# Moving the first feed-forward weight's magnitude scan from VectorE to ScalarE, and rescheduling the feed-forward bias and scale set-up in chunk 0

A Trainium2 kernel in raw Bass, reviewed for correctness before it was run.

## The reference

~~~python
import numpy as np
import jax
import jax.numpy as jnp
def _softmax(x, axis=-1):
    return jax.nn.softmax(x, axis=axis)
def _gelu(x):
    return jax.nn.gelu(x, approximate=True)
def _silu(x):
    return jax.nn.silu(x)
def _sigmoid(x):
    return jax.nn.sigmoid(x)
def _layernorm(x, axis=-1, eps=1e-05):
    m = jnp.mean(x, axis=axis, keepdims=True)
    v = jnp.var(x, axis=axis, keepdims=True)
    return (x - m) / jnp.sqrt(v + eps)
def _scatter_add(tgt, idx, src, axis=0):
    return tgt.at[idx].add(src)
def _segment_sum(src, seg, n):
    return jax.ops.segment_sum(src, seg, n)
kernel_name = 'mk_xattn_seq_d1_seqx_r2_0a49e6'
def setup_inputs(seed: int=0):
    np.random.seed(seed)
    _w = jnp.asarray
    def _rec_inputs():
        import jax
        import jax.numpy as jnp
        _rk = jax.random.key(seed)
        x = -0.0005207 + 1.001 * jax.random.normal(jax.random.fold_in(_rk, 1), (8, 1024, 512), jnp.float32)
        _lenS = 1024 - jax.random.randint(jax.random.fold_in(_rk, 7), (8,), 0, max(1, 1024 // 4) + 1, jnp.int32)
        _lenS2 = 64 - jax.random.randint(jax.random.fold_in(_rk, 8), (8,), 0, max(1, 64 // 4) + 1, jnp.int32)
        _ctx_1024P = jax.random.normal(jax.random.fold_in(_rk, 11), (8, 16, 512), jnp.float32)
        _ctx_1024c = jax.random.dirichlet(jax.random.fold_in(_rk, 511), 0.3 * jnp.ones((16,), jnp.float32), (8, 64))
        _ctx_1024t = jnp.einsum('bsk,bkd->bsd', _ctx_1024c, _ctx_1024P)
        _ctx_1024t = _ctx_1024t * jax.lax.rsqrt(jnp.mean(jnp.square(_ctx_1024t)) + 1e-12) * 0.953939
        ctx_1024 = 4.13588e-05 + 0.999923 * (_ctx_1024t + 0.3 * jax.random.normal(jax.random.fold_in(_rk, 611), (8, 64, 512), jnp.float32))
        return (x, ctx_1024)
    x, ctx_1024 = _rec_inputs()
    def _L0_xattn_setup():
        import jax, jax.numpy as jnp
        import numpy as np
        B, S, R, D, H, FF = (2, 512, 4, 512, 16, 2048)
        HD = D // H
        NEG_INF = jnp.float32(-jnp.inf)
        def _layer_norm(x, g, b, eps=1e-05):
            m = jnp.mean(x, axis=-1, keepdims=True)
            v = jnp.mean((x - m) ** 2, axis=-1, keepdims=True)
            return (x - m) * jax.lax.rsqrt(v + eps) * g + b
        def _forward(query, context, wq, wk, wv, bq, bk, bv, wo, bo, ln1_g, ln1_b, ln2_g, ln2_b, w1, b1, w2, b2):
            Bq, Sq, Dm = query.shape
            Sc = context.shape[1]
            hd = Dm // H
            q = _layer_norm(query, ln1_g, ln1_b)
            qh = (q @ wq + bq).reshape(Bq, Sq, H, hd)
            kh = (context @ wk + bk).reshape(Bq, Sc, H, hd)
            vh = (context @ wv + bv).reshape(Bq, Sc, H, hd)
            scale = 1.0 / jnp.sqrt(jnp.float32(hd))
            scores = jnp.einsum('bqhd,bkhd->bhqk', qh, kh) * scale
            pos_in_block = jnp.arange(Sc) % Sq
            allowed = pos_in_block[None, :] <= jnp.arange(Sq)[:, None]
            scores = jnp.where(allowed[None, None, :, :], scores, NEG_INF)
            probs = jax.nn.softmax(scores, axis=-1)
            o = jnp.einsum('bhqk,bkhd->bqhd', probs, vh).reshape(Bq, Sq, Dm)
            attn_out = o @ wo + bo
            x = query + attn_out
            h = _layer_norm(x, ln2_g, ln2_b)
            ff = jax.nn.gelu(h @ w1 + b1, approximate=False) @ w2 + b2
            return x + ff
        key = jax.random.key(seed)
        ks = jax.random.split(key, 10)
        sc = 0.02
        return {'query': jax.random.normal(ks[0], (B, S, D), dtype=jnp.float32), 'context': jax.random.normal(ks[1], (B, S * R, D), dtype=jnp.float32), 'wq': jax.random.normal(ks[2], (D, D), dtype=jnp.float32) * sc, 'wk': jax.random.normal(ks[3], (D, D), dtype=jnp.float32) * sc, 'wv': jax.random.normal(ks[4], (D, D), dtype=jnp.float32) * sc, 'bq': jnp.zeros((D,), jnp.float32), 'bk': jnp.zeros((D,), jnp.float32), 'bv': jnp.zeros((D,), jnp.float32), 'wo': jax.random.normal(ks[5], (D, D), dtype=jnp.float32) * sc, 'bo': jnp.zeros((D,), jnp.float32), 'ln1_g': jnp.ones((D,), jnp.float32), 'ln1_b': jnp.zeros((D,), jnp.float32), 'ln2_g': jnp.ones((D,), jnp.float32), 'ln2_b': jnp.zeros((D,), jnp.float32), 'w1': jax.random.normal(ks[6], (D, FF), dtype=jnp.float32) * sc, 'b1': jnp.zeros((FF,), jnp.float32), 'w2': jax.random.normal(ks[7], (FF, D), dtype=jnp.float32) * sc, 'b2': jnp.zeros((D,), jnp.float32)}
    _L0_xattn_all = _L0_xattn_setup()
    _L0_xattn_in = {k: v for k, v in _L0_xattn_all.items() if k in ('wq', 'wk', 'wv', 'bq', 'bk', 'bv', 'wo', 'bo', 'ln1_g', 'ln1_b', 'ln2_g', 'ln2_b', 'w1', 'b1', 'w2', 'b2')}
    del _L0_xattn_all
    return {'x': x, 'ctx_1024': ctx_1024, 'L0_xattn_wq': _L0_xattn_in['wq'], 'L0_xattn_wk': _L0_xattn_in['wk'], 'L0_xattn_wv': _L0_xattn_in['wv'], 'L0_xattn_bq': _L0_xattn_in['bq'], 'L0_xattn_bk': _L0_xattn_in['bk'], 'L0_xattn_bv': _L0_xattn_in['bv'], 'L0_xattn_wo': _L0_xattn_in['wo'], 'L0_xattn_bo': _L0_xattn_in['bo'], 'L0_xattn_ln1_g': _L0_xattn_in['ln1_g'], 'L0_xattn_ln1_b': _L0_xattn_in['ln1_b'], 'L0_xattn_ln2_g': _L0_xattn_in['ln2_g'], 'L0_xattn_ln2_b': _L0_xattn_in['ln2_b'], 'L0_xattn_w1': _L0_xattn_in['w1'], 'L0_xattn_b1': _L0_xattn_in['b1'], 'L0_xattn_w2': _L0_xattn_in['w2'], 'L0_xattn_b2': _L0_xattn_in['b2']}
def reference(x, ctx_1024, L0_xattn_wq, L0_xattn_wk, L0_xattn_wv, L0_xattn_bq, L0_xattn_bk, L0_xattn_bv, L0_xattn_wo, L0_xattn_bo, L0_xattn_ln1_g, L0_xattn_ln1_b, L0_xattn_ln2_g, L0_xattn_ln2_b, L0_xattn_w1, L0_xattn_b1, L0_xattn_w2, L0_xattn_b2):
    import jax
    import jax.numpy as jnp
    def _L0_xattn_ref(query, context, wq, wk, wv, bq, bk, bv, wo, bo, ln1_g, ln1_b, ln2_g, ln2_b, w1, b1, w2, b2):
        import jax, jax.numpy as jnp
        import numpy as np
        B, S, R, D, H, FF = (2, 512, 4, 512, 16, 2048)
        HD = D // H
        NEG_INF = jnp.float32(-jnp.inf)
        def _layer_norm(x, g, b, eps=1e-05):
            m = jnp.mean(x, axis=-1, keepdims=True)
            v = jnp.mean((x - m) ** 2, axis=-1, keepdims=True)
            return (x - m) * jax.lax.rsqrt(v + eps) * g + b
        def _forward(query, context, wq, wk, wv, bq, bk, bv, wo, bo, ln1_g, ln1_b, ln2_g, ln2_b, w1, b1, w2, b2):
            Bq, Sq, Dm = query.shape
            Sc = context.shape[1]
            hd = Dm // H
            q = _layer_norm(query, ln1_g, ln1_b)
            qh = (q @ wq + bq).reshape(Bq, Sq, H, hd)
            kh = (context @ wk + bk).reshape(Bq, Sc, H, hd)
            vh = (context @ wv + bv).reshape(Bq, Sc, H, hd)
            scale = 1.0 / jnp.sqrt(jnp.float32(hd))
            scores = jnp.einsum('bqhd,bkhd->bhqk', qh, kh) * scale
            pos_in_block = jnp.arange(Sc) % Sq
            allowed = pos_in_block[None, :] <= jnp.arange(Sq)[:, None]
            scores = jnp.where(allowed[None, None, :, :], scores, NEG_INF)
            probs = jax.nn.softmax(scores, axis=-1)
            o = jnp.einsum('bhqk,bkhd->bqhd', probs, vh).reshape(Bq, Sq, Dm)
            attn_out = o @ wo + bo
            x = query + attn_out
            h = _layer_norm(x, ln2_g, ln2_b)
            ff = jax.nn.gelu(h @ w1 + b1, approximate=False) @ w2 + b2
            return x + ff
        return _forward(query, context, wq, wk, wv, bq, bk, bv, wo, bo, ln1_g, ln1_b, ln2_g, ln2_b, w1, b1, w2, b2)
    x = _L0_xattn_ref(x, ctx_1024, L0_xattn_wq, L0_xattn_wk, L0_xattn_wv, L0_xattn_bq, L0_xattn_bk, L0_xattn_bv, L0_xattn_wo, L0_xattn_bo, L0_xattn_ln1_g, L0_xattn_ln1_b, L0_xattn_ln2_g, L0_xattn_ln2_b, L0_xattn_w1, L0_xattn_b1, L0_xattn_w2, L0_xattn_b2)
    return x
_drawn_inputs = setup_inputs
def setup_inputs(seed=0):
    import zlib
    import numpy as np
    out = dict(_drawn_inputs(seed))
    spreads = {'L0_xattn_bq': (0.0, 0.8),
     'L0_xattn_bk': (0.0, 0.8),
     'L0_xattn_bv': (0.0, 0.1),
     'L0_xattn_bo': (0.0, 0.1),
     'L0_xattn_ln1_g': (1.0, 0.6),
     'L0_xattn_ln1_b': (0.0, 0.8),
     'L0_xattn_ln2_g': (1.0, 0.2),
     'L0_xattn_ln2_b': (0.0, 0.342),
     'L0_xattn_b1': (0.0, 0.1),
     'L0_xattn_b2': (0.0, 0.1)}
    factors = {'L0_xattn_wq': 6.651, 'L0_xattn_wk': 6.537}
    for name, (base, spread) in spreads.items():
        noise = np.random.default_rng([zlib.crc32(name.encode()), seed]).standard_normal(out[name].shape)
        drawn = base * np.exp(spread * noise) if base else spread * noise
        out[name] = jnp.asarray(drawn.astype(out[name].dtype))
    for name, factor in factors.items():
        out[name] = (out[name] * factor).astype(out[name].dtype)
    return out
~~~

## The kernel before

This version passed the check below.

Parts that the change does not touch are left out, as marked.

~~~python
from contextlib import ExitStack
import numpy as np
import concourse.bass as bass
from concourse import mybir
F32 = mybir.dt.float32
F16 = mybir.dt.float16
BF16 = mybir.dt.bfloat16
I32 = mybir.dt.int32
ALU = mybir.AluOpType
ACT = mybir.ActivationFunctionType
AX_X = mybir.AxisListType.X
AX_XY = mybir.AxisListType.XY
P = 128
D = 512
KT = D // P
HEADS = 16
HD = D // HEADS
GH = P // HD
BATCH = 8
SQ = 1024
SC = 64
NCTX = BATCH * SC
FF = 2048
NJ = FF // P
CHUNK = 512
TT = CHUNK // P
HALF = CHUNK // 2
NCHUNK = BATCH * SQ // CHUNK
NPAIR = HEADS // 2
EPS = 1e-5
MASKED = -(2.0 ** 120)
TINY = 1e-18
LN_SCALE = 2.0 ** 10
PROB_SCALE = 2.0 ** 14
LN_BOUND = D
LAG = 3
GROUPS = NJ + LAG
PLAN = {
# ... lines 39 to 46 left out
         ("G", 3), ("D", 2), ("D", 3)],
    27: [("N", 0), ("N", 1), ("N", 2), ("N", 3)],
    29: [("A", 0), ("A", 1), ("C", 0), ("A", 2)], 30: [("C", 1), ("A", 3), ("C", 2)], 31: [("C", 3)],
}
PLAN_FIRST = {
    0: [("Q", 0)], 1: [("Q", 1)], 2: [("Q", 2)], 3: [("Q", 3)],
    4: [("S", 0)], 5: [("W", 2)], 6: [("S", 1), ("E", 0), ("U", 0)], 7: [("W", 3)],
    8: [("S", 2), ("E", 1), ("U", 1)], 9: [("S", 3), ("E", 2), ("U", 2)], 10: [("E", 3), ("U", 3)],
    12: [("Z", 0), ("L", 0)], 13: [("Z", 1), ("L", 1)], 14: [("Z", 2), ("L", 2)], 15: [("Z", 3), ("L", 3)],
    16: [("V", 0), ("V", 1)], 17: [("V", 2), ("V", 3)],
    18: [("O", 0)], 19: [("O", 1)], 20: [("O", 2)], 21: [("O", 3)],
    22: [("H", 0)], 23: [("H", 1)], 24: [("H", 2)], 25: [("H", 3)],
    27: [("N", 0), ("N", 1)], 28: [("N", 2), ("N", 3)],
    29: [("A", 0), ("A", 1), ("C", 0), ("A", 2)], 30: [("C", 1), ("A", 3), ("C", 2)], 31: [("C", 3)],
}
W2_SUMS_AT = (0, 1, 20, 21)
BIAS_ROWS_AT, BIAS_COLUMNS_AT = 0, 2
SCALES_AT = 8
REDUCE_AT = {2: (4, 6), 3: (22, 24)}
CONV_FROM = 12
W2_SCALES_AT = 26
def wait(eng, sem, value):
    if isinstance(value, int) and value <= 0:
        return
    eng.wait_ge(sem, value)
def cross_attention_block(nc, x, context, wq, wk, wv, bq, bk, bv, wo, bo,
                          ln1_g, ln1_b, ln2_g, ln2_b, w1, b1, w2, b2, out):
    x_tiles = x.rearrange("b (n p) d -> (b n) p d", p=P)
    out_tiles = out.rearrange("b (n p) d -> (b n) p d", p=P)
    ctx_rows = context.rearrange("b s d -> (b s) d").rearrange("(n p) d -> p n d", p=P)
    with ExitStack() as ctx:
        def sb(name, shape, dt):
            return ctx.enter_context(nc.sbuf_tensor(name, shape, dt))
        def sem(name):
            return ctx.enter_context(nc.semaphore(name))
        wq_hi, wq_lo = (sb(n, [P, KT, D], F16) for n in ("wq_hi", "wq_lo"))
        wo_hi, wo_lo = (sb(n, [P, KT, D], F16) for n in ("wo_hi", "wo_lo"))
        PIECE = KT * D
        N1, N2 = FF // D, NJ // KT
        w1_all = sb("w1_all", [P, 2 * KT * FF], F16)
        w1_pairs = w1_all[:, :].rearrange("p (n a k m) -> p n a k m", n=N1, a=2, k=KT)
        w2_all = sb("w2_all", [P, 2 * NJ * D], F16)
        w2_pairs = w2_all[:, :].rearrange("p (k a n) -> p k a n", k=NJ, a=2)
        w2_hi, w2_lo = w2_pairs[:, :, 0], w2_pairs[:, :, 1]
        w1_raw = [w2_all[:, :].bitcast(F32)[:, n * PIECE:(n + 1) * PIECE].rearrange("p (k n) -> p k n", k=KT)
                  for n in range(N1)]
        early = [w1_all[:, n * PIECE:(n + 1) * PIECE].rearrange("p (k n) -> p k n", k=KT) for n in range(6)]
        wk_hi, wk_lo, wv_hi, wv_lo, ctxT_hi, ctxT_lo = early
# ... lines 95 to 97 left out
        bias_rows_sb = w1_all[:, 0:2 * D].bitcast(F32)
        w2_raw = [w1_all[:, 2 * n * PIECE:2 * (n + 1) * PIECE].bitcast(F32).rearrange("p (k n) -> p k n", k=KT)
                  for n in range(N1 // 2, N1)]
        ARENA = 34 * D
        arena = sb("arena", [P, ARENA], F32)
# ... lines 103 to 107 left out
        NG = 4
# ... lines 109 to 126 left out
        def raw(at, n):
            return arena[:, at + n * PIECE:at + (n + 1) * PIECE].rearrange("p (k n) -> p k n", k=KT)
        ctx_raw, wk_raw, wv_raw, wq_raw, wo_raw = (raw(raw_at, n) for n in range(5))
        unused = arena[:, gelu_at + PIECE:gelu_at + PIECE + PIECE // 2].bitcast(BF16)
        w2_raw += [raw(raw2_at, n) for n in range(N2 // 2)]
        x_sb = sb("x_sb", [P, TT, D], F32)
        xhat = sb("xhat", [P, 2, D], F32)
# ... lines 134 to 146 left out
        mask_k = sb("mask_k", [P, 2], F16)
        W2_ORDER = (2, 3, 0, 1)
        NV = 6 * KT + NJ
        vec_rows = sb("vec_rows", [NV, P], F32)
# ... lines 151 to 156 left out
        gs2 = sb("gs2", [P, KT], F32)
        MC, MK, MV, MBK, MBV, MQ, MG1, MBQ, MO, MG2, MB1, M1 = range(12)
        M2 = M1 + N1
        ROUNDS = (slice(MC, MQ), slice(MQ, MO), slice(MO, M2), slice(M2, M2 + N2))
        maxima = sb("maxima", [P, M2 + N2], F32)
        gmax = sb("gmax", [P, M2 + N2], F32)
        row_max = sb("row_max", [P, 4], F32)
        on_diagonal = sb("on_diagonal", [P, 4, 8], F32)
# ... lines 165 to 182 left out
        ff2_ps = ctx.enter_context(nc.psum_tensor("ff2_ps", [P, TT, D], F32))
        ff1_ps = ctx.enter_context(nc.psum_tensor("ff1_ps", [P, 2, CHUNK], F32))
        at_ps = ctx.enter_context(nc.psum_tensor("at_ps", [P, 2, CHUNK], F32))
# ... lines 186 to 242 left out
        CONV_K = convert_pieces(wk_raw, lambda k: col(AK), wk_hi, wk_lo)
        CONV_Q = convert_pieces(wq_raw, lambda k: gs1[:, k:k + 1], wq_hi, wq_lo)
        CONV_O = convert_pieces(wo_raw, lambda k: col(AO), wo_hi, wo_lo)
# ... lines 246 to 252 left out
        CONV_FIRST = len(conversions)
        for piece, n in ((convert_w2, 0), (convert_w1, 1), (convert_w1, 2), (convert_w2, 1), (convert_w1, 3),
                         (convert_w2, 2), (convert_w2, 3)):
            piece(n)
        def conversions_at(c, position):
            if isinstance(c, int) and c == 0:
                n = position - CONV_FROM
# ... lines 260 to 268 left out
            return []
        def plan(c, position):
            return (PLAN_FIRST if isinstance(c, int) and c == 0 else PLAN).get(position, [])
        def halves(c, t):
# ... lines 273 to 285 left out
        def _(sp):
            sp.dma_start(ctx_raw, ctx_rows).then_inc(ctx_loaded, 16)
            sp.dma_start(wk_raw, wk.rearrange("(k p) n -> p k n", p=P)).then_inc(w_loaded[W_K], 16)
            row = 0
            for v in (bq, bk, ln1_g, ln1_b, ln2_g, ln2_b, b1):
                n = v.shape[0] // P
                sp.dma_start(vec_rows[row:row + n, :], v.rearrange("(k p) -> k p", p=P)).then_inc(vecs_loaded, 16)
                row += n
            sp.dma_start(wv_raw, wv.rearrange("(k p) n -> p k n", p=P)).then_inc(w_loaded[W_V], 16)
            sp.dma_start(bv_row, bv.rearrange("(a n) -> a n", a=1).to_broadcast([P, D])).then_inc(bv_loaded, 16)
            sp.dma_start(wq_raw, wq.rearrange("(k p) n -> p k n", p=P)).then_inc(w_loaded[W_Q], 16)
            for t in range(TT):
                sp.dma_start(x_sb[:, t], x_tiles[t]).then_inc(x_loaded[t], 16)
            for v, dst in ((bo, bo_row[:, :]), (b2, b2_row[:, :])):
                sp.dma_start(dst, v.rearrange("(a n) -> a n", a=1).to_broadcast([P, D])).then_inc(rows_loaded, 16)
            for s in range(2):
                for q in range(GH):
                    for e in range(2):
                        at = (8 * s + 2 * q + e) * HD
                        sp.dma_start(wo_raw[q * HD:(q + 1) * HD, 2 * s + e], wo[at:at + HD, :]
                                     ).then_inc(w_loaded[W_O], 16)
            for n in range(N1):
                sp.dma_start(w1_raw[n], w1[:, n * D:(n + 1) * D].rearrange("(k p) n -> p k n", p=P)
                             ).then_inc(w_loaded[W_1 + n], 16)
            def load_w2(n):
                sp.dma_start(w2_raw[n], w2[n * D:(n + 1) * D, :].rearrange("(k p) n -> p k n", p=P)
                             ).then_inc(w_loaded[W_2 + n], 16)
            for n in W2_ORDER[:2]:
                load_w2(n)
# ... lines 315 to 339 left out
            def slot(c, par, attn, ff, batch):
                first = isinstance(c, int) and c == 0
                loads = attn and not (isinstance(c, int) and c == NCHUNK - 1)
                if attn:
# ... lines 344 to 350 left out
                    for t in range(TT):
                        if loads:
                            load_x(c, t)
                        if t and not first:
                            move_norm(c, TT + t - 1, hT[par], h_moved)
                    if not first:
                        move_norm(c, TT + 3, hT[par], h_moved)
                if loads:
# ... lines 359 to 369 left out
        def _(pool):
# ... lines 371 to 390 left out
            def values_bias(n):
                pool.wait_ge(kv_full_set, KT + n + 1)
                nc.gpsimd.tensor_tensor(kv_full[n % 2], kv_full[n % 2], bv_row, ALU.add).then_inc(v_biased, 1)
            def values_low(n):
# ... lines 395 to 400 left out
            def slot(c, par, attn, ff, batch):
                first = isinstance(c, int) and c == 0
                def key_blocks():
                    for a in range(2):
# ... lines 405 to 427 left out
                if not attn:
                    add_b2()
                    return
                if first:
                    key_blocks()
                    pool.wait_ge(v_moved, 6 * 16)
# ... lines 434 to 441 left out
                    add_bo()
                else:
                    if batch is not None:
                        pool.wait_ge(v_ps, 4 * c)
# ... lines 446 to 457 left out
                        rstd_of(c + 1, t)
            slots(pool, slot, loads=True)
        @block.scalar
        def _(act):
            def convert(n):
                src, scale, hi, lo = conversions[n]
                for piece in range(N2):
                    if n == conv_w2[piece] - KT:
                        act.wait_ge(conv_lo, conv_w1[piece])
                    if n == conv_w1[piece] - KT and piece >= N1 // 2:
                        act.wait_ge(conv_lo, conv_w2[piece - N1 // 2])
                nc.scalar.activation(hi, src, ACT.Copy, scale=scale).then_inc(conv_hi, 1)
            def magnitudes(n, sums_before):
                act.wait_ge(w_loaded[n], HEADS * 16 if n == W_O else 16)
                wait(act, sums_ready, sums_before)
                src, column = (wo_raw, MO) if n == W_O else (w2_raw[n - W_2], M2 + n - W_2)
                nc.scalar.activation(unused, src.rearrange("p k n -> p (k n)"), ACT.Abs,
                                     accum_out=maxima[:, column:column + 1]).then_inc(sums_ready, 1)
            def bias_rows(n, width, into):
                act.wait_ge(bias_rows_ps[n], 1)
                nc.scalar.activation(into, bias_bank[n][:, 0:width], ACT.Copy).then_inc(bias_rows_set[n], 1)
            act.wait_ge(ctxT_ps, 1)
            act.wait_ge(scales_ready[0], 1)
            for k in range(KT):
                nc.scalar.activation(ctxT_hi[:, k], ctxT_banks[k], ACT.Copy, scale=col(AC)).then_inc(ctx_hi, 1)
                convert(k)
            bias_rows(0, P, q_full[0][:, 0:P])
            for k in range(KT):
                nc.scalar.activation(wv_hi[:, k], wv_raw[:, k], ACT.Copy, scale=col(AV))
                nc.scalar.activation(wv_raw[:, k], wv_raw[:, k], ACT.Copy, scale=col(AV)).then_inc(wv_scaled, 1)
            act.wait_ge(kv_scales_ready, 1)
            for m in range(KT):
                act.wait_ge(kv_ps, m + 1)
                if m >= 2:
                    act.wait_ge(kv_out, m - 1)
                for into, done in ((kv_full[m % 2], kv_full_set), (kT_sb[:, 0, m], kv_hi)):
                    nc.scalar.activation(into, ff1_ps[:, m % 2, :], ACT.Identity,
                                         bias=bkp[:, m:m + 1], scale=col(CK)).then_inc(done, 1)
            def step(c, par, kind, t):
                bank = at_ps[:, t % 2, :]
                if kind in "TH":
                    done, into, hi = (t_ps, t_hi, aT_hi) if kind == "T" else (h_ps, h_hi, hT[par][:, 0])
                    act.wait_ge(done, 4 * c + t + 1)
                    nc.scalar.activation(hi[:, :, t * P:(t + 1) * P], bank.rearrange("p (k n) -> p k n", k=KT),
                                         ACT.Copy).then_inc(into, 1)
                elif kind in "GA":
                    ahead, n = (0, TT + t) if kind == "G" else (1, t)
                    if ahead and isinstance(c, int) and c == NCHUNK - 1:
                        return
                    act.wait_ge(ln_out, 8 * c + (8 * ahead + n + 1))
                    wait(act, q_moved[t] if kind == "G" else h_moved[t], 16 * c)
                    nc.scalar.activation(norm_hl[:, t, 0], xhat[:, t % 2], ACT.Copy).then_inc(n_hi, 1)
                elif kind == "Q":
# ... lines 511 to 520 left out
                elif kind == "Z":
                    act.wait_ge(p_norm, 4 * c + t + 1)
                    if t < 2:
                        act.wait_ge(s_ps, 4 * c + TT)
                        wait(act, z_moved[t + 2], 16 * c)
                    else:
                        act.wait_ge(z_moved[t - 2], 16 * c + 16)
                    nc.scalar.activation(phl[:, t % 2, 0], probs[t], ACT.Copy, scale=PROB_SCALE).then_inc(z_hi, 1)
# ... lines 529 to 531 left out
            def values_full(n):
                act.wait_ge(kv_ps, KT + n + 1)
                act.wait_ge(kv_out, KT + n - 1)
                nc.scalar.activation(kv_full[n % 2], ff1_ps[:, n % 2, :], ACT.Copy, scale=col(CV)
                                     ).then_inc(kv_full_set, 1)
            def values_high(n):
                act.wait_ge(v_biased, n + 1)
                nc.scalar.activation(v_sb[:, 0, 2 * n], kv_full[n % 2], ACT.Copy).then_inc(kv_hi, 1)
            step(0, 0, "T", 0)
            step(0, 0, "T", 1)
            values_full(0)
            act.wait_ge(scales_ready[1], 1)
            for n in range(CONV_K, CONV_Q):
                convert(n)
            values_high(0)
            step(0, 0, "T", 2)
            values_full(1)
            step(0, 0, "T", 3)
            values_high(1)
            magnitudes(W_O, 0)
            def slot(c, par, attn, ff, batch):
                first = isinstance(c, int) and c == 0
                for g in range(GROUPS):
                    if first and 2 * g == BIAS_ROWS_AT:
                        bias_rows(1, D, bias_rows_sb)
                    if first and 2 * g == CONV_FROM:
                        act.wait_ge(scales_ready[2], 1)
                    if ff and g < NJ:
                        act.wait_ge(ff1_done, NJ * c + (g + 1 - NJ))
                        if g >= 2:
                            act.wait_ge(g_lo, NJ * c + (g - 1 - NJ))
                        else:
                            wait(act, g_lo, NJ * c + (-NJ))
                        nc.scalar.activation(gelu_full[g % 2], ff1_ps[:, g % 2, :], ACT.Gelu,
                                             bias=b1p[:, g:g + 1], scale=col(C1)).then_inc(g_full, 1)
                    for position in (2 * g, 2 * g + 1):
                        if attn:
                            for kind, t in plan(c, position):
                                step(c, par, kind, t)
                        for n in conversions_at(c, position):
                            convert(n)
                        if first and position in W2_SUMS_AT:
                            n = W2_SUMS_AT.index(position)
                            magnitudes(W_2 + W2_ORDER[n], n + 1)
                if first:
                    act.wait_ge(scales_ready[3], 1)
            slots(act, slot, loads=True)
        @block.vector
        def _(dve):
            links = [0]
            def link(ins):
                links[0] += 1
                ins.then_inc(chain, 1)
                dve.wait_ge(chain, links[0])
            nc.vector.memset(mask_k[:, :], 0.0).then_inc(chain, 1)
            nc.vector.memset(minus_half[:, :], -0.5).then_inc(chain, 1)
            nc.vector.memset(ones[:, :], 1.0).then_inc(chain, 1)
            links[0] += 3
            dve.wait_ge(chain, 3)
# ... lines 591 to 593 left out
            dve.wait_ge(const_set, 1)
            def norm_stats(c, n, src):
                nc.vector.bn_stats(stats[:, n, :], src)
                nc.vector.drain()
                nc.vector.bn_aggr(mv[:, n, :], stats[:, n, :]).then_inc(ln_mv, 1)
                dve.wait_ge(ln_mv, 8 * c + n + 1)
                nc.vector.tensor_scalar(ve[:, n:n + 1], mv[:, n, 1:2], EPS, LN_SCALE ** -2, ALU.add, ALU.mult
                                        ).then_inc(ln_ve, 1)
            def norm_apply(c, n, src):
                dve.wait_ge(ln_rstd, 8 * c + n + 1)
                k = n % TT
# ... lines 605 to 609 left out
                elif isinstance(c, int) and c == 1 and n < 2:
                    dve.wait_ge(h_ps, n + 3)
                else:
                    dve.wait_ge(n_lo, 8 * c + (n - 9))
                nc.vector.tensor_scalar(xhat[:, k % 2, :], src, mv[:, n, 0:1], rstd[:, n:n + 1],
                                        ALU.subtract, ALU.mult).then_inc(ln_out, 1)
            def norm_low(c, n):
                t = n % TT
                dve.wait_ge(n_hi, 8 * c + (n - 7))
                nc.vector.tensor_tensor(norm_hl[:, t, 1], xhat[:, t % 2], norm_hl[:, t, 0], ALU.subtract
                                        ).then_inc(n_lo, 1)
            def low(lo, src, factor, hi, done):
                nc.vector.scalar_tensor_tensor(lo, src, factor, hi, ALU.mult, ALU.subtract).then_inc(done, 1)
            def convert(n):
                src, scale, hi, lo = conversions[n]
                dve.wait_ge(conv_hi, n + 1)
                low(lo, src, scale, hi, conv_lo)
            def maximum_rows(n):
                w = widths[n]
# ... lines 629 to 632 left out
            def maxima_everywhere(n):
                dve.wait_ge(gmax_ps[n], 1)
                link(nc.vector.tensor_copy(gmax[:, ROUNDS[n]], spread[n]))
            def absmax(n, src, axis=AX_X, done=None):
                nc.vector.tensor_reduce(maxima[:, n:n + 1], src, axis, ALU.max, apply_absolute_value=True
                                        ).then_inc(done or chain, 1)
                links[0] += done is None
            dve.wait_ge(ctx_loaded, 16)
            absmax(MC, ctx_raw, AX_XY)
            dve.wait_ge(w_loaded[W_K], 16)
            absmax(MK, wk_raw, AX_XY)
            dve.wait_ge(cols_ps, 1)
            nc.vector.tensor_copy(cols[:, :], at_ps[:, 0, 0:NV]).then_inc(cols_set, 1)
            dve.wait_ge(cols_set, 1)
            absmax(MG1, cols[:, G1:G1 + KT])
            absmax(MBK, cols[:, BK:BK + KT])
            absmax(MG2, cols[:, G2:G2 + KT])
            dve.wait_ge(w_loaded[W_V], 16)
            absmax(MV, wv_raw, AX_XY)
            dve.wait_ge(bv_loaded, 16)
            absmax(MBV, bv_row, done=max_ready[0])
            def bounds(first, last=None):
                return bound[:, first:(first if last is None else last) + 1]
            def a(first, last=None):
                return power[:, first:(first if last is None else last) + 1]
            def r(first, last=None):
                return inverse[:, first:(first if last is None else last) + 1]
            def gm(first, last=None):
                return gmax[:, first:(first if last is None else last) + 1]
            def sc(first, last=None):
                return scales[:, first:(first if last is None else last) + 1]
            def times(out, *terms):
                src, *rest = terms
                if len(rest) == 1:
                    link(nc.vector.tensor_scalar(out, src, rest[0], None, ALU.mult))
                else:
                    link(nc.vector.tensor_scalar(out, src, rest[0], rest[1], ALU.mult, ALU.mult))
            def powers(first, last):
                link(nc.vector.tensor_scalar(a(first, last).bitcast(I32), bounds(first, last).bitcast(I32),
                                             0x7F800000, None, ALU.bitwise_and))
                link(nc.vector.reciprocal(r(first, last), a(first, last)))
            maximum_rows(0)
            maxima_everywhere(0)
# ... lines 676 to 691 left out
            def query_bias():
                dve.wait_ge(w_loaded[W_Q], 16)
                absmax(MQ, wq_raw, AX_XY)
                dve.wait_ge(biases_ps[0], 1)
                link(nc.vector.tensor_tensor(bqp[:, :], bias_cols[0][:, 0:P:P // KT], cols[:, BQ:BQ + KT], ALU.add))
                absmax(MBQ, bqp[:, :], done=max_ready[1])
            def first_stats(t):
                dve.wait_ge(x_loaded[t], 16)
# ... lines 700 to 704 left out
                times(bounds(LQ), gm(MQ), gm(MG1))
                link(nc.vector.scalar_tensor_tensor(bounds(LBQ), bounds(LQ), LN_BOUND, gm(MBQ), ALU.mult, ALU.add))
                powers(LQ, LBQ)
                times(sc(AQ), r(LQ), 2.0 ** 13)
                times(gs1[:, :], cols[:, G1:G1 + KT], col(AQ))
                times(sc(SQY), r(LBQ), 2.0 ** 14)
                times(sc(CQ), r(LBQ), a(LQ), 2.0 ** -9)
                times(sc(CE), a(LBQ), a(LBK), 2.0 ** -28 * float(HD) ** -0.5)
                nc.vector.tensor_scalar(bqp[:, :], bqp[:, :], col(SQY), None, ALU.mult).then_inc(scales_ready[1], 1)
            query_bias()
            for t in range(TT):
                first_stats(t)
            query_scales()
            for t in range(2):
                norm_apply(0, t, x_sb[:, t])
            def feed_forward_maximum(n):
                dve.wait_ge(w_loaded[W_1 + n], 16)
                absmax(M1 + n, w1_raw[n], AX_XY)
            def feed_forward_bias():
                dve.wait_ge(biases_ps[1], 1)
                link(nc.vector.tensor_tensor(
                    b1p[:, :].rearrange("p (n b) -> p b n", b=KT),
                    bias_cols[1].rearrange("p (b n r) -> p b n r", b=KT, n=N1)[:, :, :, 0],
                    cols[:, B1F:B1F + NJ].rearrange("p (n b) -> p b n", b=KT), ALU.add))
                absmax(MB1, b1p[:, :], done=max_ready[2])
            def feed_forward_scales():
                link(nc.vector.reduce_max(tmp[:, 0:1], gm(M1, M2 - 1), AX_X))
                link(nc.vector.tensor_scalar(tmp[:, 0:1], tmp[:, 0:1], TINY, None, ALU.max))
                link(nc.vector.tensor_scalar(tmp[:, 1:2], gm(MG2), TINY, None, ALU.max))
                link(nc.vector.tensor_scalar(bounds(LO), gm(MO), TINY, None, ALU.max))
                times(bounds(L1), tmp[:, 0:1], tmp[:, 1:2])
                link(nc.vector.scalar_tensor_tensor(bounds(LBG), bounds(L1), LN_BOUND, gm(MB1), ALU.mult, ALU.add))
                powers(L1, LBG)
# ... lines 738 to 744 left out
            def w2_scales():
                link(nc.vector.reduce_max(bounds(L2), gm(M2, M2 + N2 - 1), AX_X))
                link(nc.vector.tensor_scalar(bounds(L2), bounds(L2), TINY, None, ALU.max))
                powers(L2, L2)
                times(sc(C2), a(LBG), a(L2), 2.0 ** -27)
                nc.vector.tensor_scalar(sc(A2), r(L2), 2.0 ** 13, None, ALU.mult).then_inc(scales_ready[3], 1)
                dve.wait_ge(scales_ready[3], 1)
            def T_step(c, t):
                dve.wait_ge(t_hi, 4 * c + t + 1)
                rows = slice(t * P, (t + 1) * P)
                low(aT_lo[:, :, rows], at_ps[:, t % 2, :].rearrange("p (k n) -> p k n", k=KT), 1.0,
                    aT_hi[:, :, rows], t_lo)
                if t < 2:
                    norm_apply(c, t + 2, x_sb[:, t + 2])
            T_step(0, 0)
            T_step(0, 1)
            for n in range(CONV_K, CONV_Q):
                convert(n)
            T_step(0, 2)
            T_step(0, 3)
            for n in range(N1 // 2):
                feed_forward_maximum(n)
            def aside(c, position):
                if isinstance(c, int) and c == 0:
                    if position < N1 - N1 // 2:
                        feed_forward_maximum(N1 // 2 + position)
                    if position == BIAS_COLUMNS_AT:
                        feed_forward_bias()
                    for n, (rows_at, spread_at) in REDUCE_AT.items():
                        if position == rows_at:
                            maximum_rows(n)
                        if position == spread_at:
                            maxima_everywhere(n)
                    if position == SCALES_AT:
                        feed_forward_scales()
                    if position == W2_SCALES_AT:
                        w2_scales()
                for n in conversions_at(c, position):
                    convert(n)
            def slot(c, par, attn, ff, batch):
                last = isinstance(c, int) and c == NCHUNK - 1
# ... lines 786 to 877 left out
        def _(pe):
# ... lines 879 to 884 left out
                        i += 1
                return last
            pe.wait_ge(const_set, 1)
            pe.wait_ge(ctx_loaded, 16)
            for k in range(KT):
                for n in range(KT):
                    last = nc.tensor.transpose(ff2_ps[:, k, n * P:(n + 1) * P], ctx_raw[:, n, k * P:(k + 1) * P],
                                               ident[:, :])
            last.then_inc(ctxT_ps, 1)
            pe.wait_ge(vecs_loaded, 7 * 16)
            nc.tensor.transpose(at_ps[:, 0, 0:NV], vec_rows[:, :], ident[0:NV, 0:NV]).then_inc(cols_ps, 1)
            def maximum_rows(n):
                if n < len(ROUNDS) - 1:
                    pe.wait_ge(max_ready[n], 1)
                if n >= 2:
                    pe.wait_ge(sums_ready, 1 if n == 2 else N2 + 1)
                nc.tensor.transpose(turned[n], maxima[:, ROUNDS[n]], ident[:, :]).then_inc(rows_ps[n], 1)
            def maxima_everywhere(n):
                pe.wait_ge(diagonal_set[n], 1)
                nc.tensor.matmul(spread[n], ones[0:widths[n], :], on_diagonal[0:widths[n], n, 0:widths[n]],
                                 start=True, stop=True).then_inc(gmax_ps[n], 1)
            def bias_rows(n, ln_b, weight):
                quarter = P // KT
                for k in range(KT):
                    for m in range(KT):
                        w = weight(k, m)
                        last = nc.tensor.matmul(bias_bank[n][m * quarter:(m + 1) * quarter, 0:w.shape[-1]],
                                                cols[:, ln_b + k:ln_b + k + 1].to_broadcast([P, quarter]), w,
                                                start=(k == 0), stop=(k == KT - 1))
                last.then_inc(bias_rows_ps[n], 1)
            def bias_columns(n, width, rows):
                pe.wait_ge(bias_rows_set[n], 1)
                for b in range(width // P):
                    last = nc.tensor.transpose(bias_cols[n][:, b * P:(b + 1) * P], rows[:, b * P:(b + 1) * P],
# ... lines 919 to 922 left out
            maxima_everywhere(0)
            pe.wait_ge(w_loaded[W_Q], 16)
            bias_rows(0, B1LN, lambda k, m: wq_raw[:, k, m * P:(m + 1) * P])
            bias_columns(0, P, q_full[0])
# ... lines 927 to 931 left out
            def T_step(c, t):
                pe.wait_ge(ln_out, 8 * c + t + 1)
                if t < 2:
                    wait(pe, h_lo, 4 * c + (t - 1))
                else:
                    pe.wait_ge(t_lo, 4 * c + (t - 1))
                transposes(xhat[:, t % 2, :], at_ps[:, t % 2, :], t_ps)
# ... lines 939 to 941 left out
                if m >= 2:
                    pe.wait_ge(kv_hi, m - 1)
                cut = slice(m * P, (m + 1) * P)
                triple(ff1_ps[:, m % 2, :], [((wk_hi[:, k, cut], wk_lo[:, k, cut]), (ctxT_hi[:, k], ctxT_lo[:, k]))
                                             for k in range(KT)]).then_inc(kv_ps, 1)
                if m == 0:
                    maximum_rows(1)
                elif m == 1:
                    maxima_everywhere(1)
            for t in range(2):
                T_step(0, t)
            pe.wait_ge(wv_out, KT)
            def values(n):
                if n < 2:
                    pe.wait_ge(kv_hi, KT - 1 + n)
                elif n == 2:
                    pe.wait_ge(bias_rows_set[1], 1)
                elif n == 3:
                    pe.wait_ge(max_ready[2], 1)
                cut = slice(n * P, (n + 1) * P)
                triple(ff1_ps[:, n % 2, :], [((ctxT_hi[:, k, cut], ctxT_lo[:, k, cut]), (wv_hi[:, k], wv_lo[:, k]))
                                             for k in range(KT)]).then_inc(kv_ps, 1)
            for t in range(2, TT):
                values(t - 2)
                T_step(0, t)
            pe.wait_ge(conv_lo, CONV_Q)
            pe.wait_ge(const_set, 2)
            pe.wait_ge(const_dve, 1)
            def slot(c, par, attn, ff, batch):
                def step(kind, t):
                    bank = at_ps[:, t % 2, :]
                    rows = slice(t * P, (t + 1) * P)
                    if kind == "T":
                        T_step(c, t)
# ... lines 976 to 987 left out
                    elif kind == "S":
# ... lines 989 to 992 left out
                        elif isinstance(c, int) and c == 0:
                            wait(pe, s_sub, t - 1)
                        else:
                            pe.wait_ge(s_sub, 4 * c + t)
                        for g in range(KT):
# ... lines 998 to 1004 left out
                    elif kind == "V" and t % 2 == 0:
                        if t == 0:
# ... lines 1007 to 1009 left out
                            for n in range(TT):
                                pe.wait_ge(z_moved[n], 16 * c + 16)
                        else:
                            pe.wait_ge(v_lo, 4 * c + 2)
                        for n, (s, a) in enumerate(((0, 0), (0, 1), (1, 0))):
# ... lines 1015 to 1029 left out
                            pe.wait_ge(x1_set, 4 * c + (t - 1))
                        triple(bank, [((aT_hi[:, k, rows], aT_lo[:, k, rows]), (wo_hi[:, k], wo_lo[:, k]))
                                      for k in range(KT)]).then_inc(o_ps, 1)
                    elif kind == "H":
                        pe.wait_ge(ln_out, 8 * c + (TT + t + 1))
                        if t < 2:
                            pe.wait_ge(x1_set, 4 * c + (t + 3))
                        else:
                            pe.wait_ge(h_lo, 4 * c + (t - 1))
                        transposes(xhat[:, t % 2, :], bank, h_ps)
                old = hT[1 - par]
                for g in range(GROUPS):
                    if isinstance(c, int) and c == 0 and 2 * g == BIAS_ROWS_AT:
                        for n in range(N1):
                            pe.wait_ge(w_loaded[W_1 + n], 16)
                        pe.wait_ge(kv_full_set, KT + 2)
                        bias_rows(1, B2LN, lambda k, m: w1_raw[m][:, k])
                    if isinstance(c, int) and c == 0 and 2 * g == BIAS_COLUMNS_AT:
                        bias_columns(1, D, bias_rows_sb)
                    if ff and g < NJ:
                        if g % KT == 0 and isinstance(c, int) and c == 1:
                            pe.wait_ge(conv_lo, conv_w1[g // KT])
                        if g == 0 and isinstance(c, int) and c == 1:
                            pe.wait_ge(h_lo, 4)
                        elif g == 0:
                            for n in range(TT):
                                pe.wait_ge(h_moved[n], 16 * c + (-16))
                        if g >= 2:
                            pe.wait_ge(g_full, NJ * c + (g - 1 - NJ))
                        else:
                            wait(pe, g_full, NJ * c + (-NJ))
                        cut = slice(g % KT * P, (g % KT + 1) * P)
                        w1_hi, w1_lo = (w1_pairs[:, g // KT, a] for a in range(2))
                        triple(ff1_ps[:, g % 2, :], [((w1_hi[:, k, cut], w1_lo[:, k, cut]), (old[:, 0, k], old[:, 1, k]))
# ... lines 1064 to 1067 left out
                    if isinstance(c, int) and c == 0:
                        for n, (rows_at, spread_at) in REDUCE_AT.items():
                            if 2 * g == rows_at:
                                maximum_rows(n)
# ... lines 1072 to 1091 left out
            for c in range(NCHUNK):
                slot(c, c % 2, True, c > 0, None if c % 2 else c // 2)
            slot(NCHUNK, 0, False, True, None)
INPUTS = ["x", "ctx_1024"] + ["L0_xattn_" + n for n in (
    "wq", "wk", "wv", "bq", "bk", "bv", "wo", "bo", "ln1_g", "ln1_b", "ln2_g", "ln2_b", "w1", "b1", "w2", "b2")]
def kernel(**inputs):
# ... lines 1098 to 1101 left out
    for name in INPUTS:
        a = np.ascontiguousarray(inputs[name])
        arrays[f"in_{name}"] = a
        args.append(nc.dram_tensor(f"in_{name}", a.shape, mybir.dt.from_np(a.dtype), kind="ExternalInput").ap())
    out = nc.dram_tensor("out_x", (BATCH, SQ, D), F32, kind="ExternalOutput").ap()
# ... lines 1107 to 1110 left out
~~~

## The change

The scan of `w1` that sizes the fp16 high/low split moves off VectorE. ScalarE now sums absolute values with `accum_out`, as it already does for `wo` and `w2`. The fold of `ln2_b @ w1`, the third maximum reduction and the feed-forward scales move later in chunk 0, behind the query, score and last value projections. PSUM guards, `sums_ready` counts and the first conversion position are adjusted to match.

~~~diff
--- before.py
+++ after.py
@@ -58,13 +58,14 @@
     22: [("H", 0)], 23: [("H", 1)], 24: [("H", 2)], 25: [("H", 3)],
     27: [("N", 0), ("N", 1)], 28: [("N", 2), ("N", 3)],
     29: [("A", 0), ("A", 1), ("C", 0), ("A", 2)], 30: [("C", 1), ("A", 3), ("C", 2)], 31: [("C", 3)],
 }
-W2_SUMS_AT = (0, 1, 20, 21)
-BIAS_ROWS_AT, BIAS_COLUMNS_AT = 0, 2
-SCALES_AT = 8
-REDUCE_AT = {2: (4, 6), 3: (22, 24)}
-CONV_FROM = 12
+W1_SUMS_AT = (0, 1, 2)
+W2_SUMS_AT = (3, 4, 20, 21)
+BIAS_ROWS_AT, BIAS_COLUMNS_AT = 10, 12
+SCALES_AT = 14
+REDUCE_AT = {2: (12, 14), 3: (22, 24)}
+CONV_FROM = 14
 W2_SCALES_AT = 26
 def wait(eng, sem, value):
     if isinstance(value, int) and value <= 0:
         return
@@ -469,9 +470,10 @@
                 nc.scalar.activation(hi, src, ACT.Copy, scale=scale).then_inc(conv_hi, 1)
             def magnitudes(n, sums_before):
                 act.wait_ge(w_loaded[n], HEADS * 16 if n == W_O else 16)
                 wait(act, sums_ready, sums_before)
-                src, column = (wo_raw, MO) if n == W_O else (w2_raw[n - W_2], M2 + n - W_2)
+                src, column = ((wo_raw, MO) if n == W_O else (w1_raw[n - W_1], M1 + n - W_1) if n < W_2 else
+                               (w2_raw[n - W_2], M2 + n - W_2))
                 nc.scalar.activation(unused, src.rearrange("p k n -> p (k n)"), ACT.Abs,
                                      accum_out=maxima[:, column:column + 1]).then_inc(sums_ready, 1)
             def bias_rows(n, width, into):
                 act.wait_ge(bias_rows_ps[n], 1)
@@ -548,12 +550,13 @@
             values_full(1)
             step(0, 0, "T", 3)
             values_high(1)
             magnitudes(W_O, 0)
+            magnitudes(W_1, 1)
             def slot(c, par, attn, ff, batch):
                 first = isinstance(c, int) and c == 0
                 for g in range(GROUPS):
-                    if first and 2 * g == BIAS_ROWS_AT:
+                    if first and 2 * g == BIAS_COLUMNS_AT:
                         bias_rows(1, D, bias_rows_sb)
                     if first and 2 * g == CONV_FROM:
                         act.wait_ge(scales_ready[2], 1)
                     if ff and g < NJ:
@@ -569,11 +572,14 @@
                             for kind, t in plan(c, position):
                                 step(c, par, kind, t)
                         for n in conversions_at(c, position):
                             convert(n)
+                        if first and position in W1_SUMS_AT:
+                            n = W1_SUMS_AT.index(position) + 1
+                            magnitudes(W_1 + n, n + 1)
                         if first and position in W2_SUMS_AT:
                             n = W2_SUMS_AT.index(position)
-                            magnitudes(W_2 + W2_ORDER[n], n + 1)
+                            magnitudes(W_2 + W2_ORDER[n], N1 + n + 1)
                 if first:
                     act.wait_ge(scales_ready[3], 1)
             slots(act, slot, loads=True)
         @block.vector
@@ -716,11 +722,8 @@
                 first_stats(t)
             query_scales()
             for t in range(2):
                 norm_apply(0, t, x_sb[:, t])
-            def feed_forward_maximum(n):
-                dve.wait_ge(w_loaded[W_1 + n], 16)
-                absmax(M1 + n, w1_raw[n], AX_XY)
             def feed_forward_bias():
                 dve.wait_ge(biases_ps[1], 1)
                 link(nc.vector.tensor_tensor(
                     b1p[:, :].rearrange("p (n b) -> p b n", b=KT),
@@ -761,14 +764,10 @@
             for n in range(CONV_K, CONV_Q):
                 convert(n)
             T_step(0, 2)
             T_step(0, 3)
-            for n in range(N1 // 2):
-                feed_forward_maximum(n)
             def aside(c, position):
                 if isinstance(c, int) and c == 0:
-                    if position < N1 - N1 // 2:
-                        feed_forward_maximum(N1 // 2 + position)
                     if position == BIAS_COLUMNS_AT:
                         feed_forward_bias()
                     for n, (rows_at, spread_at) in REDUCE_AT.items():
                         if position == rows_at:
@@ -896,9 +895,9 @@
             def maximum_rows(n):
                 if n < len(ROUNDS) - 1:
                     pe.wait_ge(max_ready[n], 1)
                 if n >= 2:
-                    pe.wait_ge(sums_ready, 1 if n == 2 else N2 + 1)
+                    pe.wait_ge(sums_ready, N1 + 1 if n == 2 else N1 + N2 + 1)
                 nc.tensor.transpose(turned[n], maxima[:, ROUNDS[n]], ident[:, :]).then_inc(rows_ps[n], 1)
             def maxima_everywhere(n):
                 pe.wait_ge(diagonal_set[n], 1)
                 nc.tensor.matmul(spread[n], ones[0:widths[n], :], on_diagonal[0:widths[n], n, 0:widths[n]],
@@ -953,12 +952,10 @@
             pe.wait_ge(wv_out, KT)
             def values(n):
                 if n < 2:
                     pe.wait_ge(kv_hi, KT - 1 + n)
-                elif n == 2:
-                    pe.wait_ge(bias_rows_set[1], 1)
-                elif n == 3:
-                    pe.wait_ge(max_ready[2], 1)
+                else:
+                    pe.wait_ge(kv_full_set, KT + n - 1)
                 cut = slice(n * P, (n + 1) * P)
                 triple(ff1_ps[:, n % 2, :], [((ctxT_hi[:, k, cut], ctxT_lo[:, k, cut]), (wv_hi[:, k], wv_lo[:, k]))
                                              for k in range(KT)]).then_inc(kv_ps, 1)
             for t in range(2, TT):
@@ -1041,11 +1038,12 @@
                 for g in range(GROUPS):
                     if isinstance(c, int) and c == 0 and 2 * g == BIAS_ROWS_AT:
                         for n in range(N1):
                             pe.wait_ge(w_loaded[W_1 + n], 16)
-                        pe.wait_ge(kv_full_set, KT + 2)
+                        pe.wait_ge(kv_full_set, KT + 3)
                         bias_rows(1, B2LN, lambda k, m: w1_raw[m][:, k])
                     if isinstance(c, int) and c == 0 and 2 * g == BIAS_COLUMNS_AT:
+                        pe.wait_ge(kv_full_set, KT + 4)
                         bias_columns(1, D, bias_rows_sb)
                     if ff and g < NJ:
                         if g % KT == 0 and isinstance(c, int) and c == 1:
                             pe.wait_ge(conv_lo, conv_w1[g // KT])
~~~

## The check

The check is the build for the chip, then a run in the instruction-level simulator with its race detector on. The run must end, and the outputs must be finite and agree with the reference within bounds. The ways it can end:

A. it passes
B. a data race: two accesses to the same memory (SBUF, PSUM or DRAM) that nothing orders, a PSUM bank conflict among them
C. a semaphore race: a wait that different increments can meet, or an increment or clear that is not ordered with a wait and can change what the wait sees
D. deadlock or hang: instructions wait on each other for ever, whether the build finds the cycle, the simulator stops, or the run times out
E. NaN or inf turns up in an output or on the way
F. wrong values: finite, but they differ from the reference by more than the check allows
G. a read of memory that was never written or still holds another tile's data, or an access out of bounds
H. the build refuses the kernel: no space, an operand or instruction that the hardware rules do not allow, or a check of the builder such as low-precision accumulation
I. the chip stops the program with an error

## The review, before the run

**Counts on `sums_ready`.** The order is `W_O` (waits 0), `W_1` (1), three more `w1` pieces at positions 0–2 (2, 3, 4), then four `w2` pieces (5–8). With N1 = N2 = 4 the totals are 5 and 9. PE waits for `N1 + 1` and `N1 + N2 + 1`, which match. Only ScalarE increments it, in series.

**Columns and operands.** `M1 + n - W_1` fills the columns inside `ROUNDS[2]`. `w1_raw` flattens to 2048 elements, the size of `unused`. The removed `absmax` calls take their `links` increments with them, so the `chain` counts stay consistent.

**`w1_raw` ordering.** ScalarE waits on `w_loaded` itself. VectorE's later read in `convert` follows `conv_hi`. PE waits on all four loads before `bias_rows(1, ...)`. Safe.

**`ff1_ps` banks.** The old guards imply that the bias rows use bank 0 and the bias columns bank 1.
- `values(2)` and `values(3)` now wait for `KT + 1` and `KT + 2`, the evacuations of values 0 and 1 from the same banks.
- `bias_rows` waits for `KT + 3` (bank 0 emptied) and `bias_columns` for `KT + 4` (bank 1 emptied).
- Chunk 1's first use follows `conv_lo`, which comes after both bias reads. Safe.

**`bias_rows_sb`.** It aliases the start of `w1_all`. `convert_w1(0)` overwrites it only after `scales_ready[2]`, which follows PE's transposes. Safe.

**Numerics.** A row sum near 33 replaces a maximum near 0.1, so about eight bits of headroom go. Scaled `w1` is still of order 5. Scaled gelu is a few tenths, and its residual, near 1e-4, is far above the fp16 subnormal step. No overflow, and error stays near 1e-7.

**Arena.** `wo_raw` now lives through about position 17 instead of 15. The overlay map is not shown, so a small race risk remains.

**Engine order in chunk 0.**
- Position 10: PE forms the rows.
- Position 12: ScalarE evacuates them at the top of its group, PE transposes, VectorE runs `feed_forward_bias` and `maximum_rows(2)`. `Z`/`L` 0 and 1 need nothing later. This resolves.
- Position 14 is where `SCALES_AT`, the spread of round 2 and `CONV_FROM` now all fall. They were 8, 6 and 12.

At the top of group 7, before any step of position 14, ScalarE executes `if first and 2 * g == CONV_FROM: act.wait_ge(scales_ready[2], 1)`. Only after it does ScalarE run `("Z", 2)`, which raises `z_hi` to 3. VectorE raises `scales_ready[2]` in `aside(0, 14)`. VectorE's plan for position 14 holds `("L", 2)`, the low half of the same probabilities, which must wait for that third `z_hi`.

If VectorE runs its plan steps before `aside`, the cycle closes. `L(2)` waits for `Z(2)`, ScalarE waits for `scales_ready[2]`, and `feed_forward_scales` sits behind `L(2)`. The old four-position gap hid this.

VectorE's loop is not shown, but plan first is likelier:
- ScalarE's visible loop runs the plan, then conversions, then sums.
- The plan mixes dependent ScalarE and VectorE steps in one position, such as `("A", 0), ("A", 1), ("C", 0), ("A", 2)`. There `A` 2 seems to need `C` 0 to free its `xhat` buffer. A conversion placed ahead of the plan at such a position would itself block.

If `aside` runs first, the spread, the scales, ScalarE's `Z(2)` and the conversion at position 14 complete in turn. Moving `CONV_FROM` later is no easy escape, because `wo` must be converted before `("O", 0)` at position 18.

Least trust: the equality of `SCALES_AT` and `CONV_FROM` at 14, with ScalarE's wait at the group's top.

A 0.30, B 0.06, C 0.01, D 0.57, E 0.01, F 0.03, G 0.01, H 0.01, I 0.00

Forecast: D

## The result

The version deadlocked.

~~~text
DeadlockException: Deadlock detected!
simulate(): machine quiescent with 25 timeline(s) still parked — deadlock:
  core 0 I-1076: parked on SemWait { wait: SyncWait { sync_type: semaphore, id: 133, ant_name: Some("scales_ready2"), wait_mode: sem_ge_imm, wait_value: Some(1), wait_reg: None }, receive_overhead_ns: 4 }
  core 0 I-115: parked on SemWait { wait: SyncWait { sync_type: semaphore, id: 214, ant_name: Some("z_lo"), wait_mode: sem_ge_imm, wait_value: Some(3), wait_reg: None }, receive_overhead_ns: 0 }
  core 0 I-2120: parked on SemWait { wait: SyncWait { sync_type: semaphore, id: 213, ant_name: Some("z_hi"), wait_mode: sem_ge_imm, wait_value: Some(3), wait_reg: None }, receive_overhead_ns: 7 }
  core 0 I-2122: parked on DeviceAcquire { device: Engine { engine: DVE, component: WAIT_STAGE }, role: OTHER, parts: DeviceParts { mask: 65535, mode: 0 } }
  core 0 I-2124: parked on DeviceAcquire { device: Engine { engine: DVE, component: WAIT_STAGE }, role: OTHER, parts: DeviceParts { mask: 65535, mode: 0 } }
  core 0 I-2126: parked on DeviceAcquire { device: Engine { engine: DVE, component: WAIT_STAGE }, role: OTHER, parts: DeviceParts { mask: 65535, mode: 0 } }
  core 0 I-2128: parked on DeviceAcquire { device: Engine { engine: DVE, component: WAIT_STAGE }, role: OTHER, parts: DeviceParts { mask: 65535, mode: 0 } }
  core 0 I-2130: parked on DeviceAcquire { device: Engine { engine: DVE, component: WAIT_STAGE }, role: OTHER, parts: DeviceParts { mask: 65535, mode: 0 } }
  core 0 I-2132: parked on DeviceAcquire { device: Engine { engine: DVE, component: WAIT_STAGE }, role: OTHER, parts: DeviceParts { mask: 65535, mode: 0 } }
  core 0 I-2134: parked on DeviceAcquire { device: Engine { engine: DVE, component: WAIT_STAGE }, role: OTHER, parts: DeviceParts { mask: 65535, mode: 0 } }
  core 0 I-2136: parked on DeviceAcquire { device: Engine { engine: DVE, component: WAIT_STAGE }, role: OTHER, parts: DeviceParts { mask: 65535, mode: 0 } }
  core 0 I-2144: parked on DeviceAcquire { device: Engine { engine: DVE, component: ISSUE_QUEUE }, role: OTHER, parts: DeviceParts { mask: 65535, mode: 0 } }
  core 0 I-4154: parked on SemWait { wait: SyncWait { sync_type: semaphore, id: 190, ant_name: Some("z_moved2"), wait_mode: sem_ge_imm, wait_value: Some(16), wait_reg: None }, receive_overhead_ns: 12 }
  core 0 I-637: parked on SemWait { wait: SyncWait { sync_type: semaphore, id: 172, ant_name: Some("ln_ve"), wait_mode: sem_ge_imm, wait_value: Some(5), wait_reg: None }, receive_overhead_ns: 35 }
  core 
~~~

## The repair

A later version passed the same check. Against the failing version:

~~~diff
--- before.py
+++ after.py
@@ -48,30 +48,30 @@
     27: [("N", 0), ("N", 1), ("N", 2), ("N", 3)],
     29: [("A", 0), ("A", 1), ("C", 0), ("A", 2)], 30: [("C", 1), ("A", 3), ("C", 2)], 31: [("C", 3)],
 }
 PLAN_FIRST = {
     0: [("Q", 0)], 1: [("Q", 1)], 2: [("Q", 2)], 3: [("Q", 3)],
     4: [("S", 0)], 5: [("W", 2)], 6: [("S", 1), ("E", 0), ("U", 0)], 7: [("W", 3)],
     8: [("S", 2), ("E", 1), ("U", 1)], 9: [("S", 3), ("E", 2), ("U", 2)], 10: [("E", 3), ("U", 3)],
     12: [("Z", 0), ("L", 0)], 13: [("Z", 1), ("L", 1)], 14: [("Z", 2), ("L", 2)], 15: [("Z", 3), ("L", 3)],
     16: [("V", 0), ("V", 1)], 17: [("V", 2), ("V", 3)],
-    18: [("O", 0)], 19: [("O", 1)], 20: [("O", 2)], 21: [("O", 3)],
-    22: [("H", 0)], 23: [("H", 1)], 24: [("H", 2)], 25: [("H", 3)],
+    19: [("O", 0)], 20: [("O", 1)], 21: [("O", 2)], 22: [("O", 3)],
+    23: [("H", 0)], 24: [("H", 1)], 25: [("H", 2)], 26: [("H", 3)],
     27: [("N", 0), ("N", 1)], 28: [("N", 2), ("N", 3)],
     29: [("A", 0), ("A", 1), ("C", 0), ("A", 2)], 30: [("C", 1), ("A", 3), ("C", 2)], 31: [("C", 3)],
 }
 W1_SUMS_AT = (0, 1, 2)
 W2_SUMS_AT = (3, 4, 20, 21)
 BIAS_ROWS_AT, BIAS_COLUMNS_AT = 10, 12
 SCALES_AT = 14
-REDUCE_AT = {2: (12, 14), 3: (22, 24)}
-CONV_FROM = 14
-W2_SCALES_AT = 26
+REDUCE_AT = {2: (12, 14), 3: (24, 26)}
+CONV_FROM = 15
+W2_SCALES_AT = 27
 def wait(eng, sem, value):
     if isinstance(value, int) and value <= 0:
         return
     eng.wait_ge(sem, value)
 def cross_attention_block(nc, x, context, wq, wk, wv, bq, bk, bv, wo, bo,
                           ln1_g, ln1_b, ln2_g, ln2_b, w1, b1, w2, b2, out):
     x_tiles = x.rearrange("b (n p) d -> (b n) p d", p=P)
     out_tiles = out.rearrange("b (n p) d -> (b n) p d", p=P)
     ctx_rows = context.rearrange("b s d -> (b s) d").rearrange("(n p) d -> p n d", p=P)
@@ -551,32 +551,32 @@
             step(0, 0, "T", 3)
             values_high(1)
             magnitudes(W_O, 0)
             magnitudes(W_1, 1)
             def slot(c, par, attn, ff, batch):
                 first = isinstance(c, int) and c == 0
                 for g in range(GROUPS):
                     if first and 2 * g == BIAS_COLUMNS_AT:
                         bias_rows(1, D, bias_rows_sb)
-                    if first and 2 * g == CONV_FROM:
-                        act.wait_ge(scales_ready[2], 1)
                     if ff and g < NJ:
                         act.wait_ge(ff1_done, NJ * c + (g + 1 - NJ))
                         if g >= 2:
                             act.wait_ge(g_lo, NJ * c + (g - 1 - NJ))
                         else:
                             wait(act, g_lo, NJ * c + (-NJ))
                         nc.scalar.activation(gelu_full[g % 2], ff1_ps[:, g % 2, :], ACT.Gelu,
                                              bias=b1p[:, g:g + 1], scale=col(C1)).then_inc(g_full, 1)
                     for position in (2 * g, 2 * g + 1):
                         if attn:
                             for kind, t in plan(c, position):
                                 step(c, par, kind, t)
+                        if first and position == CONV_FROM:
+                            act.wait_ge(scales_ready[2], 1)
                         for n in conversions_at(c, position):
                             convert(n)
                         if first and position in W1_SUMS_AT:
                             n = W1_SUMS_AT.index(position) + 1
                             magnitudes(W_1 + n, n + 1)
                         if first and position in W2_SUMS_AT:
                             n = W2_SUMS_AT.index(position)
                             magnitudes(W_2 + W2_ORDER[n], N1 + n + 1)
                 if first:
~~~

## Which parts matter

Each of these was run through the same check:

- the repair without its part at lines 66 to 68 (from `REDUCE_AT = {2: (12, 14), 3: (22, 24)}`) of the failing version: passed the check
- the repair without its part at lines 560 to 561 (from `if first and 2 * g == CONV_FROM:`) of the failing version: passed the check
- only the part of the repair at lines 66 to 68 (from `REDUCE_AT = {2: (12, 14), 3: (22, 24)}`) of the failing version: read memory that it had not written, or went out of bounds ("RuntimeError: Attempt to read data for sbuf tensor scales (id: 41) accessed memory that's uninitialized")
- only the part of the repair at lines 560 to 561 (from `if first and 2 * g == CONV_FROM:`) of the failing version: read memory that it had not written, or went out of bounds ("RuntimeError: Attempt to read data for sbuf tensor scales (id: 41) accessed memory that's uninitialized")
- the repair without its part at lines 574 to 574 (from `for n in conversions_at(c, position):`) of the failing version: read memory that it had not written, or went out of bounds ("RuntimeError: Attempt to read data for sbuf tensor scales (id: 41) accessed memory that's uninitialized")
- only the part of the repair at lines 57 to 58 (from `18: [("O", 0)], 19: [("O", 1)], 20: [("O", 2)], 21: [("O", 3)],`) of the failing version: deadlocked, as before

## Why

The fault is an ordering cycle between ScalarE and VectorE in chunk 0. The change set `SCALES_AT = 14` and `CONV_FROM = 14` and left ScalarE's wait at the top of the group.

ScalarE's code order in group 7 is as follows. `if first and 2 * g == CONV_FROM: act.wait_ge(scales_ready[2], 1)` comes first, since 2 * 7 = 14. The loop over positions 14 and 15 comes after it. The plan of position 14 is `[("Z", 2), ("L", 2)]`, and step `Z` ends in `.then_inc(z_hi, 1)`. `Z` 0 and 1 ran at positions 12 and 13, so the third increment of `z_hi` stands behind the wait.

VectorE's slot loop is among the lines left out, but the dump shows its order. A wait for `z_hi` of at least 3 is parked, and the instructions from I-2122 to I-2136 are queued at the DVE wait stage. That wait fits `("L", 2)`, the low half of the same probabilities. `aside(0, 14)`, which calls `feed_forward_scales()` and leads to `scales_ready[2]`, stands behind it.

So ScalarE waits for `scales_ready2`, which VectorE issues only after `L` 2. VectorE's `L` 2 waits for `z_hi` of 3, which ScalarE issues only after its wait. Neither can move.

The other parked waits fit as consequences. `z_lo` of 3 is what `L` 2 would have given. `z_moved2` of 16 matches PE's wait in step `V` 0. `ln_ve` of 5 needs the second norm of chunk 0, which is further on.

Before the change the scales came at position 8 and the conversions at 12. VectorE therefore passed `aside(0, 8)` without needing any `Z`, and the wait at the group's top did no harm.

The repair's working part is the wait placed after the plan steps: `if first and position == CONV_FROM: act.wait_ge(scales_ready[2], 1)`. ScalarE now issues `Z` 2 first, VectorE finishes `L` 2 and reaches the scales, and the wait is met. With the old wait out of the way this cures the cycle, and the new wait still guards the conversions.

The runs of parts bear this out:
- Without the inserted wait, `scales` is read uninitialised. With only the old wait deleted, the result is the same. The wait is needed and deleting it is no remedy.
- With only lines 66 to 68, `CONV_FROM = 15` is odd, so `2 * g == CONV_FROM` never holds. The old wait never runs, and `scales` is again read unwritten.
- Without the deletion at 560 to 561 the repair passes, because 15 makes that wait dead code.
- Without lines 66 to 68 the repair passes, so with the rest of the repair the wait after the plan works at position 14 too. The old wait must then be deleted.
- Moving only the `O` and `H` steps still deadlocks.

In each run that passed, the inserted wait was joined by at least one way of disabling the old one: its deletion or the odd `CONV_FROM`.

Whether the shift of `O` and `H` is needed beside these is not settled. Both passing subsets contain it. The inserted wait plus the deletion, with nothing else, was not run. The move of `w1`'s sums to ScalarE and the new PSUM guards are unchanged in the passing version, so they are not the cause.

## On a chip

It would hang on a chip too: each engine runs its own instruction stream and they meet only through semaphores, as the Trainium skill's "Trainium Architecture — The Big Picture" states, and its "PSUM — Partial Sum Buffer" calls the ScalarE and VectorE queues strict FIFO. With both waits unsatisfiable, nothing can overtake them and the execute would run into its timeout; no chip run is shown.

## The review in hindsight

The review chose D and named the cycle that the dump shows: `scales_ready[2]` on one side and `z_hi` of 3 on the other. The deciding step was to list everything that had come to fall at position 14 and to place ScalarE's wait against `("Z", 2)` in code order. The open point, whether VectorE runs its plan before `aside`, lay in omitted lines. The review said so and inferred the order from ScalarE's visible loop and the mixed `A` and `C` steps; the dump confirms it.

The remark "Moving `CONV_FROM` later is no easy escape" held up. The repair did move it to 15, but with `O` pushed to 19 and a new wait, and the run with only the constants of lines 66 to 68 changed read unwritten scales. The review gave no repair, though its own argument pointed to one: put the wait after the plan steps of the position.

The doubt about the longer life of `wo_raw` was not borne out. The repaired version starts the conversions one position later still and passes with the race detector on.

## What to carry to other kernels

When a schedule table is retimed, find every position where a producer and its consumer now share a slot. Write out each engine's order inside that slot, because a wait at the top of a group holds back every step of the group. Place a wait directly before the first instruction that needs it: deleting it here turned the deadlock into a read of unwritten scales. A guard such as `2 * g == CONV_FROM` silently disappears when the constant becomes odd.
